# Node phase: row indices fetched by sync-queue DMA instead of a Vector copy, the index table trimmed, and the Scalar engine's step order rearranged

A Trainium2 kernel in raw Bass, reviewed for correctness before it was run.

## The reference

~~~python
import numpy as np
import jax
import jax.numpy as jnp
def _softmax(x, axis=-1):
    return jax.nn.softmax(x, axis=axis)
def _gelu(x):
    return jax.nn.gelu(x, approximate=True)
def _silu(x):
    return jax.nn.silu(x)
def _sigmoid(x):
    return jax.nn.sigmoid(x)
def _layernorm(x, axis=-1, eps=1e-05):
    m = jnp.mean(x, axis=axis, keepdims=True)
    v = jnp.var(x, axis=axis, keepdims=True)
    return (x - m) / jnp.sqrt(v + eps)
def _scatter_add(tgt, idx, src, axis=0):
    return tgt.at[idx].add(src)
def _segment_sum(src, seg, n):
    return jax.ops.segment_sum(src, seg, n)
kernel_name = 'mk_gnn_resnorm_d1_gnn_r32_f482c8'
def setup_inputs(seed: int=0):
    np.random.seed(seed)
    _w = jnp.asarray
    def _rec_inputs():
        import jax
        import jax.numpy as jnp
        _gk = jax.random.key(seed)
        x = -0.0001006 + 1 * jax.random.normal(jax.random.fold_in(_gk, 1), (50000, 96), jnp.float32)
        src = jax.random.randint(jax.random.fold_in(_gk, 2), (50000,), 0, 50000, jnp.int32)
        dst = jax.random.randint(jax.random.fold_in(_gk, 3), (50000,), 0, 50000, jnp.int32)
        _o = jnp.argsort(dst, stable=True)
        src = src[_o]
        dst = dst[_o]
        edge_attr_32 = 0.000196303 + 1.00016 * jax.random.normal(jax.random.fold_in(_gk, 11), (50000, 32), jnp.float32)
        return (x, src, dst, edge_attr_32)
    x, src, dst, edge_attr_32 = _rec_inputs()
    def _L0_gnn_setup():
        import jax, jax.numpy as jnp
        import numpy as np
        N, E = (50000, 25000)
        DIN = DOUT = 96
        DE = 32
        def _egnn_conv(x, src, dst, edge_attr, W_msg, W_edge, W_root, b):
            msg = x[src] @ W_msg + edge_attr @ W_edge
            agg = jax.ops.segment_max(msg, dst, num_segments=x.shape[0])
            agg = jnp.where(jnp.isneginf(agg), 0.0, agg)
            return agg + x @ W_root + b
        key = jax.random.key(seed)
        ks = jax.random.split(key, 10)
        rn = lambda k, sh, sc: jax.random.normal(k, sh, jnp.float32) * sc
        return {'X': rn(ks[0], (N, DIN), 1.0), 'edge_index': jax.random.randint(ks[1], (2, E), 0, N, jnp.int32), 'edge_attr': rn(ks[2], (E, DE), 1.0), 'W1_msg': rn(ks[3], (DIN, DOUT), DIN ** (-0.5)), 'W1_edge': rn(ks[4], (DE, DOUT), DE ** (-0.5)), 'W1_root': rn(ks[5], (DIN, DOUT), DIN ** (-0.5)), 'b1': jnp.zeros((DOUT,), jnp.float32), 'W2_msg': rn(ks[6], (DOUT, DOUT), DOUT ** (-0.5)), 'W2_edge': rn(ks[7], (DE, DOUT), DE ** (-0.5)), 'W2_root': rn(ks[8], (DOUT, DOUT), DOUT ** (-0.5)), 'b2': jnp.zeros((DOUT,), jnp.float32)}
    _L0_gnn_all = _L0_gnn_setup()
    _L0_gnn_in = {k: v for k, v in _L0_gnn_all.items() if k in ('W1_msg', 'W1_edge', 'W1_root', 'b1', 'W2_msg', 'W2_edge', 'W2_root', 'b2')}
    del _L0_gnn_all
    return {'x': x, 'src': src, 'dst': dst, 'edge_attr_32': edge_attr_32, 'L0_gnn_W1_msg': _L0_gnn_in['W1_msg'], 'L0_gnn_W1_edge': _L0_gnn_in['W1_edge'], 'L0_gnn_W1_root': _L0_gnn_in['W1_root'], 'L0_gnn_b1': _L0_gnn_in['b1'], 'L0_gnn_W2_msg': _L0_gnn_in['W2_msg'], 'L0_gnn_W2_edge': _L0_gnn_in['W2_edge'], 'L0_gnn_W2_root': _L0_gnn_in['W2_root'], 'L0_gnn_b2': _L0_gnn_in['b2']}
def reference(x, src, dst, edge_attr_32, L0_gnn_W1_msg, L0_gnn_W1_edge, L0_gnn_W1_root, L0_gnn_b1, L0_gnn_W2_msg, L0_gnn_W2_edge, L0_gnn_W2_root, L0_gnn_b2):
    import jax
    import jax.numpy as jnp
    def _L0_gnn_ref(X, edge_index, edge_attr, W1_msg, W1_edge, W1_root, b1, W2_msg, W2_edge, W2_root, b2):
        import jax, jax.numpy as jnp
        import numpy as np
        N, E = (50000, 25000)
        DIN = DOUT = 96
        DE = 32
        def _egnn_conv(x, src, dst, edge_attr, W_msg, W_edge, W_root, b):
            msg = x[src] @ W_msg + edge_attr @ W_edge
            agg = jax.ops.segment_max(msg, dst, num_segments=x.shape[0])
            agg = jnp.where(jnp.isneginf(agg), 0.0, agg)
            return agg + x @ W_root + b
        src, dst = (edge_index[0], edge_index[1])
        c1 = jax.nn.leaky_relu(_egnn_conv(X, src, dst, edge_attr, W1_msg, W1_edge, W1_root, b1))
        c2 = jax.nn.leaky_relu(_egnn_conv(c1, src, dst, edge_attr, W2_msg, W2_edge, W2_root, b2))
        return c2
    edge_index = jnp.stack([src, dst])
    x = _layernorm(x + _L0_gnn_ref(x, edge_index, edge_attr_32, L0_gnn_W1_msg, L0_gnn_W1_edge, L0_gnn_W1_root, L0_gnn_b1, L0_gnn_W2_msg, L0_gnn_W2_edge, L0_gnn_W2_root, L0_gnn_b2), axis=-1)
    return x
_drawn_inputs = setup_inputs
def setup_inputs(seed=0):
    import zlib
    import numpy as np
    out = dict(_drawn_inputs(seed))
    spreads = {'L0_gnn_b1': (0.0, 0.1), 'L0_gnn_b2': (0.0, 0.1)}
    factors = {}
    for name, (base, spread) in spreads.items():
        noise = np.random.default_rng([zlib.crc32(name.encode()), seed]).standard_normal(out[name].shape)
        drawn = base * np.exp(spread * noise) if base else spread * noise
        out[name] = jnp.asarray(drawn.astype(out[name].dtype))
    for name, factor in factors.items():
        out[name] = (out[name] * factor).astype(out[name].dtype)
    return out
~~~

## The kernel before

This version passed the check below.

Parts that the change does not touch are left out, as marked.

~~~python
from contextlib import ExitStack
import concourse.bass as bass
from concourse import mybir
NODES = 50000
EDGES = 50000
D = 96
DE = 32
P = 128
U = 4
GROUP = P * U
GROUPS = -(-NODES // GROUP)
LAST_PARTS = (NODES - (GROUPS - 1) * GROUP) // U
SLOTS = 4
LOOPS = GROUPS // SLOTS
COLS = GROUPS * U
HP = 125
HT = EDGES // HP
HSTEPS = 8
HFIRST = 2
SPLIT = (HFIRST + HT // HSTEPS) // SLOTS
LOOKED1 = GROUPS - 1 - SPLIT * SLOTS + 1
ROWS2 = 2
COLS2 = COLS // ROWS2
SLOPE = 0.01
EPS = 1e-5
BARRED = -3.3895e38
assert EDGES == NODES and HP * HT == EDGES and LAST_PARTS * U + (GROUPS - 1) * GROUP == NODES
assert SPLIT * SLOTS == HFIRST + HT // HSTEPS and LOOKED1 + SPLIT * SLOTS == GROUPS
class Group:
    def __init__(self, i, j, late=False):
# ... lines 31 to 37 left out
        self.start = self.index * GROUP
        self.round = i + j // SLOTS
        self.pair_round = i * 2 + j // 2
    def back(self, n):
        if self.static and self.index < n:
            return None
        return Group(self.i, self.j - n, self.late)
    def on(self, n):
        if self.static and self.index + n >= GROUPS:
            return None
        return Group(self.i, self.j + n, self.late)
def each_group(eng, body, between=None):
    for j in range(SLOTS):
        body(Group(0, j))
# ... lines 52 to 61 left out
def build_gnn(nc, x, src, dst, attr, w1_msg, w1_edge, w1_root, b1, w2_msg, w2_edge, w2_root, b2, out):
    f32, bf16 = mybir.dt.float32, mybir.dt.bfloat16
    i32, i16 = mybir.dt.int32, mybir.dt.int16
    ALU, ACT, AX = mybir.AluOpType, mybir.ActivationFunctionType, mybir.AxisListType
    barred = nc.dram_tensor("barred", (EDGES,), bf16, kind="Internal").ap()
    src_rows = nc.dram_tensor("src_rows", (GROUPS * GROUP,), bf16, kind="Internal").ap()
    maxima = nc.dram_tensor("maxima", (EDGES + P, 2 * D), f32, kind="Internal").ap()
    src_side = nc.dram_tensor("src_side", (GROUPS, P, GROUP), f32, kind="Internal").ap()
    maxima_halves = maxima.rearrange("e (h d) -> (e h) d", h=2)
    def group_rows(array, g):
        return array[bass.ds(g.start, g.width), :].rearrange("(p u) d -> p u d", u=U)
    def side_of(g, first, last):
        return src_side[bass.ds(g.index, 1), first:last, 0:g.width].rearrange("o p c -> (o p) c")
    with ExitStack() as ctx:
        def make(stack):
            def sb(name, shape, dt=f32):
                return stack.enter_context(nc.sbuf_tensor(name, shape, dt))
            def ps(name, shape, dt=f32):
                return stack.enter_context(nc.psum_tensor(name, shape, dt))
            def sem(name):
                return stack.enter_context(nc.semaphore(name))
            return sb, ps, sem
        sb, ps, sem = make(ctx)
        ident = sb("ident", [P, P])
        w1 = sb("w1", [P, D])
        w2 = sb("w2", [P, D])
        root1 = sb("root1", [D, D])
        root2 = sb("root2", [D + 1, D])
        bias1 = sb("bias1", [D, 1])
        node_last = sb("node_last", [P, COLS + U], i32)
        with ExitStack() as edges:
            sb, ps, sem = make(edges)
            bars = sb("bars", [D, EDGES], bf16)
            src_last = sb("src_last", [P, COLS + U])
            src_col = sb("src_col", [P, COLS])
            iota = sb("iota", [P, COLS], i16)
            row_of = sb("row_of", [P, ROWS2])
            high = sb("high", [P, GROUPS, U], bf16)
            low = sb("low", [P, GROUPS, U], bf16)
            src_row = [sb(f"src_row{n}", [P, GROUP], bf16) for n in range(2)]
            src_hot = sb("src_hot", [P, ROWS2, GROUP], bf16)
            unused = sb("unused", [P, U, COLS2])
            picked = ps("picked", [P, U, 256])
            src_row_loaded = [sem(f"src_row_loaded{n}") for n in range(2)]
            src_hot_ready, picked_ready, looked_up = sem("src_hot_ready"), sem("picked_ready"), sem("looked_up")
            def load_src_row(sp, m):
                if not m.static or m.index >= 2:
                    sp.wait_ge(src_hot_ready, m.index - 1)
                sp.dma_start(src_row[m.pair][:, :], src_rows[bass.ds(m.start, GROUP)].partition_broadcast(P))\
                    .then_inc(src_row_loaded[m.pair], 16)
            def hot_rows(dve, m):
# ... lines 113 to 115 left out
                for k in range(ROWS2):
                    last = nc.vector.tensor_scalar(src_hot[:, k, :], src_row[m.pair][:, :], row_of[:, k:k + 1],
                                                   None, ALU.is_equal)
                last.then_inc(src_hot_ready, 1)
            def pick_rows(pe, m):
# ... lines 121 to 130 left out
            def pick_columns(dve, m):
                dve.wait_ge(picked_ready, m.index + 1)
                for u in range(U):
                    last = nc.vector.scalar_tensor_tensor(
                        out=unused[:, u, :], in0=iota[:, 0:COLS2], scalar=src_col[:, bass.ds(m.index * U + u, 1)],
                        in1=picked[:, u, 0:COLS2], op0=ALU.is_equal, op1=ALU.mult,
                        accum_out=src_last[:, bass.ds(m.index * U + u, 1)])
                last.then_inc(looked_up, 1)
            def running_maximum(g, scan, messages):
                prev = g.back(1)
                first = 0.0 if prev is None else scan[prev.pair][:, GROUP - 1:GROUP]
                return nc.vector.tensor_tensor_scan(scan[g.pair][:, 0:g.width], bars[:, bass.ds(g.start, g.width)],
                                                    messages[:, 0:g.width], first, ALU.add, ALU.max)
            with ExitStack() as phase:
                sb, ps, sem = make(phase)
                WIDE = D + DE
                index = [sb(f"index{n}", [P, U], i32) for n in range(SLOTS)]
                item = [sb(f"item{n}", [P, U, WIDE]) for n in range(SLOTS)]
                feat = [sb(f"feat{n}", [P, GROUP]) for n in range(2)]
# ... lines 150 to 196 left out
                filled = sb("filled", [P, GROUPS, U])
                hist = ps("hist", [P, COLS])
                dst_loaded, src_loaded, src_all_loaded = sem("dst_loaded"), sem("src_loaded"), sem("src_all_loaded")
                weights_loaded = sem("weights_loaded")
                bar_ready, bar_stored = sem("bar_ready"), sem("bar_stored")
                code_ready, code_stored = sem("code_ready"), sem("code_stored")
                made, const_ready, ident_ready, step = sem("made"), sem("const_ready"), sem("ident_ready"), sem("step")
                hot_ready, hot_used = sem("hot_ready"), sem("hot_used")
                counted, sums_ready, row_sums = sem("counted"), sem("sums_ready"), sem("row_sums")
# ... lines 206 to 208 left out
                def _(sp):
                    def load(g):
                        if g.back(SLOTS):
                            sp.wait_ge(gathered[g.slot], g.round * 64)
                        sp.dma_start(index[g.slot][0:g.parts, :],
                                     src[bass.ds(g.start, g.width)].rearrange("(p u) -> p u", u=U))\
                            .then_inc(index_loaded[g.slot], 16)
                        if g.static and g.index == 0:
                            sp.dma_start(dst_i[:, :], dst.rearrange("(p t) -> p t", t=HT)).then_inc(dst_loaded, 16)
# ... lines 218 to 226 left out
                    def load_bars(g):
                        if g.back(SLOTS):
                            sp.wait_ge(scanned, g.index - SLOTS + 1)
                        sp.dma_start(bars[:, bass.ds(g.start, g.width)],
                                     barred[bass.ds(g.start, g.width)].partition_broadcast(D))\
                            .then_inc(bars_loaded[g.slot], 16)
                    def body(g):
                        if not g.static or g.index >= SLOTS:
                            load(g)
                            load_bars(g)
                        elif g.index == 0:
                            for j in range(SLOTS):
                                load(Group(0, j))
                            sp.wait_ge(bar_stored, 16)
                            for j in range(SLOTS):
                                load_bars(Group(0, j))
                            whole = (GROUPS - 1) * GROUP
                            sp.dma_start(src_all[:, 0:COLS - U].rearrange("p (g u) -> p g u", u=U),
                                         src[0:whole].rearrange("(g p u) -> p g u", p=P, u=U))\
                                .then_inc(src_all_loaded, 16)
                            sp.wait_ge(const_ready, 8)
                            sp.dma_start(src_all[0:LAST_PARTS, COLS - U:COLS],
                                         src[whole:EDGES].rearrange("(p u) -> p u", u=U))\
                                .then_inc(src_all_loaded, 16)
                            sp.wait_ge(made, 1)
                            sp.dma_start(maxima[EDGES:EDGES + P, :], zero[:, :]).then_inc(zero_stored, 16)
                            sp.wait_ge(code_stored, 32)
                        if g.late and not (g.static and g.index == GROUPS - 1):
                            load_src_row(sp, Group(g.i, g.j - SPLIT * SLOTS + 1))
                    each_group(sp, body, between=lambda: load_src_row(sp, Group(0, 0)))
                    sp.wait_ge(zero_stored, 16)
                    for n in range(2):
                        sp.wait_ge(rows_stored[n], 16 * (GROUPS // 2))
                        sp.wait_ge(side_stored[n], 32 * (GROUPS // 2))
                @block.gpsimd
                def _(pool):
                    p = nc.gpsimd
                    p.memset(ident[:, :], 0.0).then_inc(const_ready, 1)
                    p.iota(iota[:, :], pattern=[[1, COLS]], base=0, channel_multiplier=0,
                           allow_small_or_imprecise_dtypes=True).then_inc(const_ready, 1)
                    p.iota(iota_rows[:, :, :], pattern=[[1, P], [0, HSTEPS]], base=0, channel_multiplier=0,
                           allow_small_or_imprecise_dtypes=True).then_inc(const_ready, 1)
                    p.iota(none_i[:, :], pattern=[[0, 1]], base=EDGES, channel_multiplier=1).then_inc(const_ready, 1)
                    p.memset(before[:, :], 1.0).then_inc(const_ready, 1)
                    p.memset(src_all[:, COLS - U:COLS], 0).then_inc(const_ready, 1)
                    p.memset(src_last[:, COLS:COLS + U], 0.0).then_inc(const_ready, 1)
                    p.memset(node_last[:, COLS:COLS + U], 0).then_inc(const_ready, 1)
                    pool.wait_ge(const_ready, 8)
                    p.affine_select(out=ident[:, :], in_=ident[:, :], compare_op=ALU.not_equal, fill=1.0,
                                    base=0, pattern=[[-1, P]], channel_multiplier=1).then_inc(ident_ready, 1)
                    def body(g):
                        pool.wait_ge(index_loaded[g.slot], (g.round + 1) * 16)
                        if g.back(SLOTS):
                            pool.wait_ge(transposed, g.index - SLOTS + 1)
                        pool.sem_inc(pool_step, 1)
                        for u in range(U):
                            p.indirect_dma_start(
                                item[g.slot][0:g.parts, u, 0:D], None, x[:, :],
                                bass.IndirectOffsetOnAxis(ap=index[g.slot][0:g.parts, u:u + 1], axis=0),
                            ).then_inc(gathered[g.slot], 16)
                        if g.static and g.index == 0:
                            p.memset(zero[:, :], 0.0).then_inc(made, 1)
                            for n in range(2):
                                p.memset(rows[n][:, :, D:2 * D], 0.0).then_inc(halves_cleared, 1)
                            p.memset(ones[:, :], 1.0).then_inc(ident_ready, 1)
                            p.affine_select(out=before[:, :], in_=before[:, :], compare_op=ALU.is_gt, fill=0.0,
                                            base=0, pattern=[[1, P]], channel_multiplier=-1).then_inc(ident_ready, 1)
                    each_group(pool, body)
                @block.tensor
                def _(pe):
                    def arrive(g):
                        pe.wait_ge(gathered[g.slot], (g.round + 1) * 64)
                        pe.wait_ge(attr_loaded[g.slot], (g.round + 1) * 16)
                        if g.back(2):
                            pe.wait_ge(feat_ready, g.index - 1)
# ... lines 302 to 354 left out
                def _(dve):
# ... lines 356 to 360 left out
                    v = nc.vector
                    chain(v.memset(dst_prev[0:1, 0:1], -1))
                    v.memset(zeros[:, :], 0.0)
                    dve.wait_ge(dst_loaded, 48)
                    chain(v.tensor_tensor(dst_prev[:, :], dst_i[:, :], dst_prev[:, :], ALU.not_equal))
                    v.tensor_scalar(bar[:, :], dst_prev[:, :], BARRED, None, ALU.mult).then_inc(bar_ready, 1)
                    v.tensor_scalar(code_a[:, :], dst_i[:, :], 2, P - 1, ALU.logical_shift_right, ALU.bitwise_and)
                    v.tensor_scalar(code_b[:, :], dst_i[:, :], 9, 2, ALU.logical_shift_right, ALU.logical_shift_left)
                    chain(v.tensor_scalar(code_c[:, :], dst_i[:, :], U - 1, None, ALU.bitwise_and))
                    chain(v.tensor_copy(row_code[:, :], code_a[:, :]))
                    chain(v.tensor_tensor(col_code[:, :], code_b[:, :], code_c[:, :], ALU.add))
                    dve.wait_ge(src_loaded, 16)
                    chain(v.tensor_scalar(code_a[:, :], src_i[:, :], 2, ROWS2 * P - 1,
                                          ALU.logical_shift_right, ALU.bitwise_and))
                    v.tensor_copy(src_code[:, :], code_a[:, :]).then_inc(code_ready, 1)
                    dve.wait_ge(const_ready, 8)
                    chain(v.tensor_copy(none[:, :], none_i[:, :]))
                    v.tensor_scalar(none1[:, :], none[:, :], 1.0, None, ALU.add)
                    for k in range(ROWS2):
                        v.tensor_scalar(row_of[:, k:k + 1], none[:, :], float(k * P - EDGES), None, ALU.add)
                    def one_hots(b):
                        if b.back(2):
                            dve.wait_ge(hot_used, b.index - 1)
                        codes = row_code[:, bass.ds(b.index * HSTEPS, HSTEPS)]
                        v.tensor_tensor(rows_hot[b.pair][:, :, :], iota_rows[:, :, :],
                                        codes.unsqueeze(1).broadcast_to([HP, P, HSTEPS]), ALU.is_equal)
                        for k in range(HSTEPS):
                            v.tensor_scalar(cols_hot[b.pair][:, k, :], iota[0:HP, :],
                                            col_code[:, bass.ds(b.index * HSTEPS + k, 1)], None,
                                            ALU.is_equal).then_inc(hot_ready, 1)
                    def body(g):
# ... lines 392 to 398 left out
                        if g.late:
                            m = Group(g.i, g.j - SPLIT * SLOTS)
                            if not (g.static and g.index == GROUPS - 1):
                                pick_columns(dve, m)
                                hot_rows(dve, m.on(1))
                        dve.wait_ge(bars_loaded[g.slot], (g.round + 1) * 16)
                        dve.wait_ge(messages_ready, g.index + 1)
                        if g.back(1):
# ... lines 407 to 410 left out
                    def finish_counts():
                        dve.wait_ge(hot_used, HT // HSTEPS)
                        chain(v.tensor_copy(counts[:, :, :], hist[:, :].rearrange("p (g u) -> p g u", u=U)))
                        v.tensor_reduce(row_sum[:, :], counts[:, :, :], AX.X, ALU.add).then_inc(row_sums, 1)
                        v.tensor_scalar(filled[:, :, :], counts[:, :, :], 0.0, None, ALU.is_gt)
                        dve.wait_ge(src_all_loaded, 32)
                        v.tensor_scalar(part_a[:, :], src_all[:, :], 10, 2, ALU.logical_shift_right,
                                        ALU.logical_shift_left)
                        chain(v.tensor_scalar(part_b[:, :], src_all[:, :], U - 1, None, ALU.bitwise_and))
                        chain(v.tensor_tensor(src_col[:, :], part_a[:, :], part_b[:, :], ALU.add))
                        dve.wait_ge(sums_ready, 1)
                        two = rows_t[:, :, :].rearrange("p u d -> p (u d)")
                        chain(v.tensor_copy(total[:, :], two[:, GROUPS:2 * GROUPS]))
                        chain(v.tensor_tensor_scan(running[:, :], total[:, :], zeros[:, :], 0.0, ALU.add, ALU.add))
                        chain(v.tensor_tensor(base[:, :], running[:, :], total[:, :], ALU.subtract))
                        add = v.tensor_tensor(base[:, :], base[:, :], two[:, 0:GROUPS], ALU.add)
                        add.then_inc(sums_read, 1)
                        dve.wait_ge(sums_read, 1)
                        chain(v.tensor_tensor(cum[:, :, 0], counts[:, :, 0], base[:, :], ALU.add))
                        for u in range(1, U):
                            chain(v.tensor_tensor(cum[:, :, u], cum[:, :, u - 1], counts[:, :, u], ALU.add))
                        chain(v.tensor_scalar(cum[:, :, :], cum[:, :, :], none1[:, 0:1], None, ALU.subtract))
                        chain(v.tensor_tensor(cum[:, :, :], cum[:, :, :], filled[:, :, :], ALU.mult))
                        chain(v.tensor_scalar(cum[:, :, :], cum[:, :, :], none[:, 0:1], None, ALU.add))
# ... lines 435 to 443 left out
                def _(act):
# ... lines 445 to 458 left out
                    def sides(g):
# ... lines 460 to 462 left out
                        s.activation(side[g.pair][:, 0:g.width], roots[:, 0:g.width], ACT.Identity,
                                     bias=bias1[:, :]).then_inc(side_ready, 1)
                    def row_copy(g):
                        act.wait_ge(rows_back, g.index + 1)
# ... lines 467 to 491 left out
            with ExitStack() as phase:
# ... lines 493 to 522 left out
                @block.gpsimd
                def _(pool):
                    def body(g):
                        pool.wait_ge(index_ready, g.index + 1)
                        if g.back(SLOTS):
                            pool.wait_ge(transposed, g.index - SLOTS + 1)
                        pool.sem_inc(pool_step, 1)
                        for u in range(U):
                            nc.gpsimd.indirect_dma_start(
                                item[g.slot][0:g.parts, u, :], None, maxima_halves[:, :],
                                bass.IndirectOffsetOnAxis(ap=index[g.slot][0:g.parts, u:u + 1], axis=0),
                            ).then_inc(gathered[g.slot], 16)
                    each_group(pool, body)
                @block.tensor
                def _(pe):
                    def arrive(g):
                        pe.wait_ge(gathered[g.slot], (g.round + 1) * 64)
                        if g.back(2):
                            pe.wait_ge(summed, g.index - 1)
# ... lines 542 to 569 left out
                def _(dve):
                    v = nc.vector
                    def take_index(g):
                        if g.back(SLOTS):
                            dve.wait_ge(gathered[g.slot], g.round * 64)
                        v.tensor_scalar(index[g.slot][0:g.parts, :], src_last[0:g.parts, bass.ds(g.index * U, U)],
                                        2.0, None, ALU.mult).then_inc(index_ready, 1)
                    def body(g):
                        if g.on(3):
                            take_index(g.on(3))
                        dve.wait_ge(transposed, g.index + 1)
                        dve.wait_ge(side_loaded[g.slot], (g.round + 1) * 16)
                        v.tensor_tensor(feat[g.slot][0:D, 0:g.width], item_t[g.pair][:, 0:g.width],
                                        feat[g.slot][0:D, 0:g.width], ALU.add).then_inc(summed, 1)
                        dve.wait_ge(summed, g.index + 1)
                        v.scalar_tensor_tensor(out=feat[g.slot][0:D, 0:g.width], in0=feat[g.slot][0:D, 0:g.width],
# ... lines 586 to 597 left out
                    for j in range(3):
                        take_index(Group(0, j))
                    each_group(dve, body, between=lambda: pick_columns(dve, Group(0, GROUPS - 1)))
                @block.scalar
# ... lines 602 to 613 left out
        with ExitStack() as phase:
            sb, ps, sem = make(phase)
            index = [sb(f"index_n{n}", [P, U], i32) for n in range(SLOTS)]
            item = [sb(f"item_n{n}", [P, U, 2 * D]) for n in range(SLOTS)]
            xs = [sb(f"xs{n}", [P, U, D]) for n in range(SLOTS)]
            x_cols = [sb(f"x_cols{n}", [D, GROUP]) for n in range(2)]
            c1 = [sb(f"c1_{n}", [D + 1, GROUP]) for n in range(2)]
            biased = [sb(f"biased{n}", [D, GROUP]) for n in range(2)]
            c2 = [sb(f"c2_{n}", [P, U, D]) for n in range(2)]
            y = [sb(f"y{n}", [P, U, D]) for n in range(2)]
            result = [sb(f"result{n}", [P, U, D]) for n in range(2)]
            stats = [sb(f"stats{n}", [P, U, 6]) for n in range(2)]
            mean_var = [sb(f"mean_var{n}", [P, U, 2]) for n in range(2)]
            std = [sb(f"std{n}", [P, U]) for n in range(2)]
            rstd = [sb(f"rstd{n}", [P, U]) for n in range(2)]
            eps = sb("eps", [P, 1])
            x_t = [ps(f"x_t{n}", [D, GROUP]) for n in range(2)]
            pre1 = [ps(f"pre1_{n}", [D, GROUP]) for n in range(2)]
            pre2 = [ps(f"pre2_{n}", [P, U, D]) for n in range(2)]
            index_ready = sem("index_ready_n")
            x_loaded = [sem(f"x_loaded_n{n}") for n in range(SLOTS)]
            gathered = [sem(f"gathered_n{n}") for n in range(SLOTS)]
            const_ready, x_transposed, x_ready = sem("const_ready"), sem("x_transposed"), sem("x_ready")
            pre1_ready, c1_ready = sem("pre1_ready"), sem("c1_ready")
            biased_ready, scaled_ready = sem("biased_ready"), sem("scaled_ready")
            pre2_ready, c2_ready = sem("pre2_ready"), sem("c2_ready")
            y_ready, stats_ready, var_ready = sem("y_ready"), sem("stats_ready"), sem("var_ready")
            std_ready, rstd_ready, result_ready = sem("std_ready"), sem("rstd_ready"), sem("result_ready")
            result_stored = [sem(f"result_stored{n}") for n in range(2)]
            pool_step, dve_step = sem("pool_step_n"), sem("dve_step")
            block = phase.enter_context(nc.Block())
            @block.sync
            def _(sp):
                def body(g):
                    if g.back(SLOTS):
                        sp.wait_ge(y_ready, g.index - SLOTS + 1)
                    sp.dma_start(xs[g.slot][0:g.parts, :, :], group_rows(x, g)).then_inc(x_loaded[g.slot], 16)
                each_group(sp, body)
                for n in range(2):
                    sp.wait_ge(result_stored[n], 16 * (GROUPS // 2))
            @block.gpsimd
            def _(pool):
                def body(g):
                    pool.wait_ge(index_ready, g.index + 1)
                    if g.back(SLOTS):
                        pool.wait_ge(pre2_ready, g.index - SLOTS + 1)
                    pool.sem_inc(pool_step, 1)
                    for u in range(U):
                        nc.gpsimd.indirect_dma_start(
                            item[g.slot][0:g.parts, u, :], None, maxima[:, :],
                            bass.IndirectOffsetOnAxis(ap=index[g.slot][0:g.parts, u:u + 1], axis=0),
                        ).then_inc(gathered[g.slot], 16)
                each_group(pool, body)
            @block.tensor
            def _(pe):
                def x_columns(g):
                    pe.wait_ge(x_loaded[g.slot], (g.round + 1) * 16)
                    if g.back(2):
                        pe.wait_ge(x_ready, g.index - 1)
# ... lines 673 to 676 left out
                def layer1(g):
# ... lines 678 to 680 left out
                    nc.tensor.matmul(pre1[g.pair][:, 0:g.width], root1[:, :], x_cols[g.pair][:, 0:g.width],
                                     start=True, stop=False)
                    pe.wait_ge(gathered[g.slot], (g.round + 1) * 64)
                    for u in range(U):
                        last = nc.tensor.matmul(pre1[g.pair][:, u:g.width:U], item[g.slot][0:g.parts, u, 0:D],
# ... lines 686 to 694 left out
                        last = nc.tensor.matmul(pre2[g.pair][0:g.parts, u, :], c1[g.pair][:, u:g.width:U],
                                                root2[:, :], start=False, stop=(u == U - 1))
                    last.then_inc(pre2_ready, 1)
                def body(g):
                    if g.on(1):
                        x_columns(g.on(1))
                    layer1(g)
                    if g.back(1):
                        layer2(g.back(1))
                x_columns(Group(0, 0))
                each_group(pe, body)
                layer2(Group(0, GROUPS - 1))
            @block.vector
            def _(dve):
                v = nc.vector
                def take_index(g):
                    if g.back(SLOTS):
                        dve.wait_ge(gathered[g.slot], g.round * 64)
                    v.tensor_scalar(index[g.slot][0:g.parts, :], node_last[0:g.parts, bass.ds(g.index * U, U)],
                                    0, None, ALU.add).then_inc(index_ready, 1)
                def leak1(g):
                    dve.wait_ge(biased_ready, g.index + 1)
                    if g.back(2):
                        dve.wait_ge(pre2_ready, g.index - 1)
                    v.scalar_tensor_tensor(out=c1[g.pair][0:D, 0:g.width], in0=biased[g.pair][:, 0:g.width],
                                           scalar=SLOPE, in1=biased[g.pair][:, 0:g.width],
                                           op0=ALU.mult, op1=ALU.max).then_inc(c1_ready, 1)
                def moments(g):
                    dve.wait_ge(scaled_ready, g.index + 1)
                    v.scalar_tensor_tensor(out=c2[g.pair][0:g.parts, :, :], in0=pre2[g.pair][0:g.parts, :, :],
                                           scalar=1.0, in1=c2[g.pair][0:g.parts, :, :],
                                           op0=ALU.mult, op1=ALU.max).then_inc(c2_ready, 1)
                    dve.wait_ge(c2_ready, g.index + 1)
                    if g.back(2):
                        dve.wait_ge(result_ready, g.index - 1)
                    v.tensor_tensor(y[g.pair][0:g.parts, :, :], c2[g.pair][0:g.parts, :, :],
                                    xs[g.slot][0:g.parts, :, :], ALU.add).then_inc(y_ready, 1)
                    dve.wait_ge(y_ready, g.index + 1)
                    for u in range(U):
# ... lines 734 to 737 left out
                    for u in range(U):
                        last = v.bn_aggr(mean_var[g.pair][0:g.parts, u, :], stats[g.pair][0:g.parts, u, :])
                    last.then_inc(var_ready, 1)
                def normalize(g):
                    dve.wait_ge(std_ready, g.index + 1)
                    v.reciprocal(rstd[g.pair][0:g.parts, :], std[g.pair][0:g.parts, :]).then_inc(rstd_ready, 1)
                    dve.wait_ge(rstd_ready, g.index + 1)
                    if g.back(2):
                        dve.wait_ge(result_stored[g.pair], g.pair_round * 16)
                    for u in range(U):
                        last = v.tensor_scalar(result[g.pair][0:g.parts, u, :], y[g.pair][0:g.parts, u, :],
                                               mean_var[g.pair][0:g.parts, u, 0:1], rstd[g.pair][0:g.parts, u:u + 1],
                                               ALU.subtract, ALU.mult)
                    last.then_inc(result_ready, 1)
                def body(g):
                    if g.on(3):
                        take_index(g.on(3))
                    leak1(g)
                    if g.back(2):
                        normalize(g.back(2))
                    if g.back(1):
                        moments(g.back(1))
                v.memset(eps[:, :], EPS).then_inc(const_ready, 1)
                for n in range(2):
                    v.memset(c1[n][D:D + 1, :], 1.0).then_inc(const_ready, 1)
                for j in range(3):
                    take_index(Group(0, j))
                each_group(dve, body)
                normalize(Group(0, GROUPS - 2))
                moments(Group(0, GROUPS - 1))
                normalize(Group(0, GROUPS - 1))
            @block.scalar
            def _(act):
                s = nc.scalar
                def x_copy(g):
                    act.wait_ge(x_transposed, g.index + 1)
                    if g.back(2):
                        act.wait_ge(pre1_ready, g.index - 1)
                    s.activation(x_cols[g.pair][:, 0:g.width], x_t[g.pair][:, 0:g.width], ACT.Copy)\
                        .then_inc(x_ready, 1)
                def bias(g):
                    act.wait_ge(pre1_ready, g.index + 1)
                    if g.back(2):
                        act.wait_ge(c1_ready, g.index - 1)
                    s.activation(biased[g.pair][:, 0:g.width], pre1[g.pair][:, 0:g.width], ACT.Identity,
                                 bias=bias1[:, :]).then_inc(biased_ready, 1)
                def scale(g):
                    act.wait_ge(pre2_ready, g.index + 1)
                    if g.back(2):
                        act.wait_ge(y_ready, g.index - 1)
                    s.activation(c2[g.pair][0:g.parts, :, :], pre2[g.pair][0:g.parts, :, :], ACT.Copy,
                                 scale=SLOPE).then_inc(scaled_ready, 1)
                def root(g):
                    act.wait_ge(var_ready, g.index + 1)
                    if g.back(2):
                        act.wait_ge(rstd_ready, g.index - 1)
                    s.activation(std[g.pair][0:g.parts, :], mean_var[g.pair][0:g.parts, :, 1], ACT.Sqrt,
                                 bias=eps[0:g.parts, :]).then_inc(std_ready, 1)
                def store(g):
                    act.wait_ge(result_ready, g.index + 1)
                    act.dma_start(group_rows(out, g), result[g.pair][0:g.parts, :, :])\
                        .then_inc(result_stored[g.pair], 16)
                def body(g):
                    if g.on(1):
                        x_copy(g.on(1))
                    if g.back(2):
                        root(g.back(2))
                    bias(g)
                    if g.back(1):
                        scale(g.back(1))
                    if g.back(3):
                        store(g.back(3))
                act.wait_ge(const_ready, 3)
                x_copy(Group(0, 0))
                each_group(act, body)
                root(Group(0, GROUPS - 2))
                scale(Group(0, GROUPS - 1))
                root(Group(0, GROUPS - 1))
                for j in range(GROUPS - 3, GROUPS):
                    store(Group(0, j))
_INS = ["x", "src", "dst", "edge_attr_32", "L0_gnn_W1_msg", "L0_gnn_W1_edge", "L0_gnn_W1_root", "L0_gnn_b1",
        "L0_gnn_W2_msg", "L0_gnn_W2_edge", "L0_gnn_W2_root", "L0_gnn_b2"]
def kernel(**inputs):
# ... lines 821 to 826 left out
    for name in _INS:
        a = _np.ascontiguousarray(inputs[name])
        arrays[f"in_{name}"] = a
        args.append(nc.dram_tensor(f"in_{name}", a.shape, _mybir.dt.from_np(a.dtype), kind="ExternalInput").ap())
    args.append(nc.dram_tensor("out_0", (NODES, D), _mybir.dt.float32, kind="ExternalOutput").ap())
# ... lines 832 to 834 left out
~~~

## The change

In the last phase the Vector engine spent one small instruction per group copying four columns of `node_last` into the index tile used by the gathers. The change gives that copy to the sync queue as an SBUF-to-SBUF DMA with one semaphore per slot, which leaves the Vector engine to the arithmetic. No group now looks three ahead, so `node_last` loses its spare columns and the memset that filled them, and `const_ready` counts seven. The Scalar engine now runs `bias(g)` before `root(g.back(2))`, so the next leaky-relu gets its input sooner.

~~~diff
--- before.py
+++ after.py
@@ -87,9 +87,9 @@
         w2 = sb("w2", [P, D])
         root1 = sb("root1", [D, D])
         root2 = sb("root2", [D + 1, D])
         bias1 = sb("bias1", [D, 1])
-        node_last = sb("node_last", [P, COLS + U], i32)
+        node_last = sb("node_last", [P, COLS], i32)
         with ExitStack() as edges:
             sb, ps, sem = make(edges)
             bars = sb("bars", [D, EDGES], bf16)
             src_last = sb("src_last", [P, COLS + U])
@@ -243,9 +243,9 @@
                             whole = (GROUPS - 1) * GROUP
                             sp.dma_start(src_all[:, 0:COLS - U].rearrange("p (g u) -> p g u", u=U),
                                          src[0:whole].rearrange("(g p u) -> p g u", p=P, u=U))\
                                 .then_inc(src_all_loaded, 16)
-                            sp.wait_ge(const_ready, 8)
+                            sp.wait_ge(const_ready, 7)
                             sp.dma_start(src_all[0:LAST_PARTS, COLS - U:COLS],
                                          src[whole:EDGES].rearrange("(p u) -> p u", u=U))\
                                 .then_inc(src_all_loaded, 16)
                             sp.wait_ge(made, 1)
@@ -269,10 +269,9 @@
                     p.iota(none_i[:, :], pattern=[[0, 1]], base=EDGES, channel_multiplier=1).then_inc(const_ready, 1)
                     p.memset(before[:, :], 1.0).then_inc(const_ready, 1)
                     p.memset(src_all[:, COLS - U:COLS], 0).then_inc(const_ready, 1)
                     p.memset(src_last[:, COLS:COLS + U], 0.0).then_inc(const_ready, 1)
-                    p.memset(node_last[:, COLS:COLS + U], 0).then_inc(const_ready, 1)
-                    pool.wait_ge(const_ready, 8)
+                    pool.wait_ge(const_ready, 7)
                     p.affine_select(out=ident[:, :], in_=ident[:, :], compare_op=ALU.not_equal, fill=1.0,
                                     base=0, pattern=[[-1, P]], channel_multiplier=1).then_inc(ident_ready, 1)
                     def body(g):
                         pool.wait_ge(index_loaded[g.slot], (g.round + 1) * 16)
@@ -372,9 +371,9 @@
                     dve.wait_ge(src_loaded, 16)
                     chain(v.tensor_scalar(code_a[:, :], src_i[:, :], 2, ROWS2 * P - 1,
                                           ALU.logical_shift_right, ALU.bitwise_and))
                     v.tensor_copy(src_code[:, :], code_a[:, :]).then_inc(code_ready, 1)
-                    dve.wait_ge(const_ready, 8)
+                    dve.wait_ge(const_ready, 7)
                     chain(v.tensor_copy(none[:, :], none_i[:, :]))
                     v.tensor_scalar(none1[:, :], none[:, :], 1.0, None, ALU.add)
                     for k in range(ROWS2):
                         v.tensor_scalar(row_of[:, k:k + 1], none[:, :], float(k * P - EDGES), None, ALU.add)
@@ -629,9 +628,9 @@
             eps = sb("eps", [P, 1])
             x_t = [ps(f"x_t{n}", [D, GROUP]) for n in range(2)]
             pre1 = [ps(f"pre1_{n}", [D, GROUP]) for n in range(2)]
             pre2 = [ps(f"pre2_{n}", [P, U, D]) for n in range(2)]
-            index_ready = sem("index_ready_n")
+            index_loaded = [sem(f"index_loaded_n{n}") for n in range(SLOTS)]
             x_loaded = [sem(f"x_loaded_n{n}") for n in range(SLOTS)]
             gathered = [sem(f"gathered_n{n}") for n in range(SLOTS)]
             const_ready, x_transposed, x_ready = sem("const_ready"), sem("x_transposed"), sem("x_ready")
             pre1_ready, c1_ready = sem("pre1_ready"), sem("c1_ready")
@@ -645,17 +644,21 @@
             @block.sync
             def _(sp):
                 def body(g):
                     if g.back(SLOTS):
+                        sp.wait_ge(gathered[g.slot], g.round * 64)
+                    sp.dma_start(index[g.slot][0:g.parts, :], node_last[0:g.parts, bass.ds(g.index * U, U)])\
+                        .then_inc(index_loaded[g.slot], 16)
+                    if g.back(SLOTS):
                         sp.wait_ge(y_ready, g.index - SLOTS + 1)
                     sp.dma_start(xs[g.slot][0:g.parts, :, :], group_rows(x, g)).then_inc(x_loaded[g.slot], 16)
                 each_group(sp, body)
                 for n in range(2):
                     sp.wait_ge(result_stored[n], 16 * (GROUPS // 2))
             @block.gpsimd
             def _(pool):
                 def body(g):
-                    pool.wait_ge(index_ready, g.index + 1)
+                    pool.wait_ge(index_loaded[g.slot], (g.round + 1) * 16)
                     if g.back(SLOTS):
                         pool.wait_ge(pre2_ready, g.index - SLOTS + 1)
                     pool.sem_inc(pool_step, 1)
                     for u in range(U):
@@ -706,13 +709,8 @@
                 layer2(Group(0, GROUPS - 1))
             @block.vector
             def _(dve):
                 v = nc.vector
-                def take_index(g):
-                    if g.back(SLOTS):
-                        dve.wait_ge(gathered[g.slot], g.round * 64)
-                    v.tensor_scalar(index[g.slot][0:g.parts, :], node_last[0:g.parts, bass.ds(g.index * U, U)],
-                                    0, None, ALU.add).then_inc(index_ready, 1)
                 def leak1(g):
                     dve.wait_ge(biased_ready, g.index + 1)
                     if g.back(2):
                         dve.wait_ge(pre2_ready, g.index - 1)
@@ -749,20 +747,16 @@
                                                mean_var[g.pair][0:g.parts, u, 0:1], rstd[g.pair][0:g.parts, u:u + 1],
                                                ALU.subtract, ALU.mult)
                     last.then_inc(result_ready, 1)
                 def body(g):
-                    if g.on(3):
-                        take_index(g.on(3))
                     leak1(g)
                     if g.back(2):
                         normalize(g.back(2))
                     if g.back(1):
                         moments(g.back(1))
                 v.memset(eps[:, :], EPS).then_inc(const_ready, 1)
                 for n in range(2):
                     v.memset(c1[n][D:D + 1, :], 1.0).then_inc(const_ready, 1)
-                for j in range(3):
-                    take_index(Group(0, j))
                 each_group(dve, body)
                 normalize(Group(0, GROUPS - 2))
                 moments(Group(0, GROUPS - 1))
                 normalize(Group(0, GROUPS - 1))
@@ -799,11 +793,11 @@
                         .then_inc(result_stored[g.pair], 16)
                 def body(g):
                     if g.on(1):
                         x_copy(g.on(1))
+                    bias(g)
                     if g.back(2):
                         root(g.back(2))
-                    bias(g)
                     if g.back(1):
                         scale(g.back(1))
                     if g.back(3):
                         store(g.back(3))
~~~

## The check

The check is the build for the chip, then a run in the instruction-level simulator with its race detector on. The run must end, and the outputs must be finite and agree with the reference within bounds. The ways it can end:

A. it passes
B. a data race: two accesses to the same memory (SBUF, PSUM or DRAM) that nothing orders, a PSUM bank conflict among them
C. a semaphore race: a wait that different increments can meet, or an increment or clear that is not ordered with a wait and can change what the wait sees
D. deadlock or hang: instructions wait on each other for ever, whether the build finds the cycle, the simulator stops, or the run times out
E. NaN or inf turns up in an output or on the way
F. wrong values: finite, but they differ from the reference by more than the check allows
G. a read of memory that was never written or still holds another tile's data, or an access out of bounds
H. the build refuses the kernel: no space, an operand or instruction that the hardware rules do not allow, or a check of the builder such as low-precision accumulation
I. the chip stops the program with an error

## The review, before the run

Sizes: GROUPS = 98, SLOTS = 4, LOOPS = 24, COLS = 392, LAST_PARTS = 84.

**Trimmed table.** The spare columns served `take_index(g.on(3))`. In a dynamic trip the last group is 95, so `on(3)` named group 98 and read columns 392 to 395. The new DMA uses `g` itself. The largest dynamic slice is 380:384, and the static tail ends at 388:392 with 84 partitions. Both fit in `[P, COLS]`. `src_last` still has its padding, and the second phase still looks ahead into it.

**`const_ready`.** The Pool increments left are `ident`, `iota`, `iota_rows`, `none_i`, `before`, `src_all` and `src_last`, which is seven. The SP, Pool and Vector waits shown all ask for seven. A wait for eight in an omitted line would hang, but the omitted engines have `ident_ready` and `hot_ready` for their operands. The last phase has its own `const_ready`, still three increments and a wait for three.

**Index tiles.** SP writes `index[g.slot]` and the Pool gathers read it.
- Read after write: Pool waits `index_loaded[g.slot] >= (g.round + 1) * 16`. There is one DMA of 16 per slot and round.
- Write after read: SP waits `gathered[g.slot] >= g.round * 64`, which is four gathers of 16 per earlier round. The next gathers on that slot need the index this DMA brings, so no later increment can meet the wait early.
- Only one index DMA per slot is ever in flight, so partial completions cannot mix. The first phase uses the same protocol in `load`.
- Pool waits for every index load, so none is outstanding at the block's end.

**`node_last` across engines.** Vector writes it in the first phase and SP's DMA now reads it two blocks later. Nothing writes it in between. The block ends already have to order different engines: the last `maxima` stores are waited for by SP alone, and Pool gathers from them in the next block. SP also waits on `scanned` during the first phase. This is the least visible ordering, because the line that writes the table is omitted.

**DMA legality.** Both sides are int32, 16 bytes per partition, with partitions in dim 0. A register offset on the SBUF side of an SP DMA already appears in `bars[:, bass.ds(g.start, g.width)]`, there as a destination. The old add of 0 is replaced by an exact copy.

**SP order and deadlock.** For group g, SP waits for gathers of g-4, loads the index, waits for y of g-4, then loads `xs`. Gather g needs pre2 of g-4. PE's `x_columns(g+1)` needs y of g-3, which Vector makes in body g-2 from work PE finished by body g-2. Each dependency points to an earlier trip, so there is no cycle.

**Scalar order.** `bias(g)` needs `pre1_ready` for g and `c1_ready` for g-2. Neither needs `root(g-2)`. `root(g-2)` waits for `var_ready` itself, and `normalize` waits for `std_ready` itself. Nothing used `biased_ready` to stand for a finished root.
- `mean_var` is rewritten by `moments(g-1)`, after `normalize(g-3)` has waited for `root(g-3)`.
- `std` is guarded by `rstd_ready`, `biased` by `c1_ready`, and `c2` by `y_ready`.
- The tail still issues root 96, scale 97, root 97, matching Vector's normalize 96, moments 97, normalize 97.

**PSUM.** The swap moves no PSUM read past its guard. `bias` still follows `pre1_ready`, and `moments` still waits for `scaled_ready` before it reads `pre2` after Scalar.

**Other.** Vector's same-engine waits (`result_ready`, `y_ready`, `c2_ready`) never depended on `take_index`. The change adds three semaphores net, and SBUF use falls by 16 bytes per partition. `index_loaded_n{n}` does not collide with the first phase's names.

Least trust: the dynamic SBUF-source DMA of `node_last`, for its ordering across blocks.

Chances: A 0.90, B 0.03, C 0.01, D 0.02, E 0.005, F 0.01, G 0.01, H 0.01, I 0.005.

Forecast: A.

## The result

The version passed the check.

## Which parts matter

Each of these was run through the same check:

- the change without its part at lines 247 to 274 (from `sp.wait_ge(const_ready, 8)`) of the kernel before: was refused by the build ("IndexError: slice (Some(392), Some(396), None) for dimension 1 is out of range [0, 392] for [128, 392] /   line 827, in kernel: build_gnn(nc, *args) /   line 261, in build_gnn: @block.gpsimd")
- the change without its part at lines 376 to 633 (from `dve.wait_ge(const_ready, 8)`) of the kernel before: deadlocked ("DeadlockException: Deadlock detected! / simulate(): machine quiescent with 19 timeline(s) still parked — deadlock: /   core 0 I-1182: parked on SemWait { wait: SyncWait { sync_type: semaphore, id: 144, ant_name: Some("const_ready"), wait_mode: sem_ge_imm, wait_value: Some(8), wait_reg: None }, receive_overhead_ns: 7 }")
- the change without its part at lines 649 to 657 (from `sp.wait_ge(y_ready, g.index - SLOTS + 1)`) of the kernel before: read memory that it had not written, or went out of bounds ("RuntimeError: Attempt to read data for sbuf tensor index_n0 (id: 88) accessed memory that's potentially conflicting with /   - bars (line 78, ")

## Why

The change holds because the new producer of the index tile is ordered with its consumer in both directions, and because the table and the semaphore total that shrank were adjusted wherever they are used. The three runs with a part left out test some of this; none isolates the pair of waits around the index tile.

**Index tiles.** SP now writes `index[g.slot]`, and the Pool gathers are the only readers printed in the last phase.
- Read after write rests on `pool.wait_ge(index_loaded[g.slot], (g.round + 1) * 16)`, against one increment of 16 per slot and round.
- Write after read rests on `sp.wait_ge(gathered[g.slot], g.round * 64)`, which is four gathers of 16 per earlier round on that slot.
- With the index DMA and the new Pool wait left out, the run stopped with "Attempt to read data for sbuf tensor index_n0", conflicting with `bars`. `bars` belongs to the closed `edges` stack. So the DMA is what gives those bytes to the new tile.

In that variant the Pool waited on `index_ready`, a Python name that the second phase also uses, and nothing refused it. How that wait came to pass is not settled by the run.

A near slip is to write `(g.round + 1) * 64` in SP's wait (not run). SP's wait stands before its index DMA, and Pool's wait for that DMA stands before the gathers. SP would wait for gathers that wait for SP.

**`const_ready` in the first phase.** Seven Pool increments remain, and the printed waits ask for 7. With `dve.wait_ge(const_ready, 8)` kept (the part left out also holds the last phase's semaphore line), the run deadlocked, parked on `const_ready` with wait value 8. Pool's seven increments stand before its own wait in code order, and no eighth is printed, so Vector waits for an increment that did not come in that run. The pass of the full change therefore also shows that no executed wait in the omitted lines still asks for 8.

**Trimmed table.** `node_last` has COLS = 392 columns. With the old memset kept, the build refused the slice 392 to 396 of a `[128, 392]` tensor. The spare columns existed for `take_index(g.on(3))`. In the last dynamic trip that named group 98. The new DMA uses `g` itself: the dynamic trips end at group 95 with columns 380:384, and the static tail ends at 388:392. Keeping the look-ahead with the trimmed table would have run past the row (not run).

**Scalar order.** `bias(g)` needs `pre1_ready` for g and `c1_ready` for g-2. Neither depends on `root(g.back(2))`, and `normalize` has its own `std_ready` wait. `std` and `mean_var` keep their guards, `rstd_ready` and `result_ready`. No run isolates this swap; it rests on the code and the pass.

**No cycle through SP.** SP's order is index g, then `xs` g, so index g+1 stands behind the wait for y of g-4. PE's `x_columns(g+1)` needs y of g-3, which Vector makes in body g-2. With two `xs` slots instead of four (not run), `x_columns(g+1)` would need y of g-1. Vector makes that in body g after `leak1(g)`. `leak1(g)` needs `bias(g)`, and that needs `layer1(g)`, which follows `x_columns(g+1)` on PE. That would close a cycle.

**Left open.** The line that writes `node_last` is not printed. That its write is ordered before SP's DMA reads follows from the pass under the race detector, not from a line that can be quoted.

## On a chip

The pass does not show whether the new index copy is faster: it moves at most 128 × 16 B = 2 KiB per group, and the Trainium skill's page "DMA: Bandwidth & Descriptors" gives each DMA a fixed cost of about 2 µs, mostly completion latency. The same page says that only the full semaphore count means the data has landed, and the Pool's wait for a multiple of 16 respects that, because each slot has its own semaphore and only one index DMA in flight on it.

## The review in hindsight

The forecast was right. Two steps decided it. One is the count of `const_ready` ("which is seven"), which the deadlocked run confirms. The other is the pair of waits around `index[g.slot]`, which no run isolates: the run without the DMA shows that the tile must be written, not that each wait is needed.

There are two small flaws. "Vector writes it in the first phase" and "Nothing writes it in between" are stated as facts about `node_last`, although the review itself says that the writing line is omitted. They should have been marked as assumptions.

The name check was also too narrow. "`index_loaded_n{n}` does not collide with the first phase's names" covers semaphore strings, but the Python variables `index_ready` and `index_loaded` are also used in earlier phases of the same function. A missed edit could therefore bind to an older semaphore without a build error, as the run on the old Pool wait shows. Reading the last phase for leftover uses of `index_ready` would have closed this; the change leaves none in the printed lines.

## What to carry to other kernels

When an increment is removed from a counting semaphore, recount the increments and recheck every wait on it: a wait left at a total that the increments no longer reach parks for ever. When a copy moves from a compute engine to a DMA queue, check both directions of its tile, the consumer's wait for the load and the DMA's wait for the last readers. When a look-ahead is removed, check that nothing else reaches into its padding, and cut the padding and its initialiser together. Where phases reuse Python names, look for leftover uses, because the build may accept a stale semaphore and fail only when the kernel runs.
